# A change to a kernel

A Trainium2 kernel in Tile for eight cores. Each change is traced through the code before it is run; then its result is given, and at the end why.

## The inputs

From the reference program:

~~~python
kernel_name = 'mk_prb_d1_jaxref_r8_b8db9f'
~~~

The reference program's inputs, by name, type and shape, before any split over the cores:

~~~text
L0_attn_x: bfloat16 [4, 512, 256]
L0_attn_Wq: bfloat16 [256, 256]
L0_attn_Wk: bfloat16 [256, 16]
L0_attn_Wv: bfloat16 [256, 16]
L0_attn_Wo: bfloat16 [256, 256]
L0_attn_bo: bfloat16 [256]
L0_ffn_router_w: bfloat16 [256, 64]
L0_ffn_router_bias: bfloat16 [64]
L0_ffn_wg: bfloat16 [64, 256, 64]
L0_ffn_wu: bfloat16 [64, 256, 64]
L0_ffn_wd: bfloat16 [64, 64, 256]
L0_ffn_swg: bfloat16 [2, 256, 256]
L0_ffn_swu: bfloat16 [2, 256, 256]
L0_ffn_swd: bfloat16 [2, 256, 256]
~~~

## The kernel

This version passes the check below.

~~~python
import numpy as np
import ml_dtypes
import concourse.bass as bass
import concourse.tile as tile
from concourse import mybir
from concourse.libnrt import (
    PhysicalAddress,
    get_dma_mask_from_physical,
    logical_to_physical_core_id,
)
F32 = mybir.dt.float32
BF16 = mybir.dt.bfloat16
ALU = mybir.AluOpType
ACTF = mybir.ActivationFunctionType
AX = mybir.AxisListType
BF = ml_dtypes.bfloat16
def input_shard_spec():
    return {
        "L0_attn_x": (("core_a", "core_b"), None, None),
        "L0_attn_Wq": (None, "hbm"),
        "L0_attn_Wo": ("hbm", None),
        "L0_ffn_wg": ("hbm", None, None),
        "L0_ffn_wu": ("hbm", None, None),
        "L0_ffn_wd": ("hbm", None, None),
        "L0_ffn_swg": ("hbm", None, None),
        "L0_ffn_swu": ("hbm", None, None),
        "L0_ffn_swd": ("hbm", None, None),
    }
def _constants():
    ident = np.eye(128, dtype=BF)
    q = np.arange(128)[:, None] % 64
    k = np.arange(128)[None, :]
    ok = (k > q) & (k <= q + 64)
    first = ok & ~((np.arange(128)[:, None] < 64) & (k < 64))
    mask_q = np.stack([np.where(first, 0.0, -1e9), np.where(ok, 0.0, -1e9)], axis=1).astype(BF)
    kk = np.arange(128)[:, None]
    j = np.arange(64)[None, :]
    okt = (kk > j) & (kk <= j + 64)
    mask_t = np.stack(
        [np.where(okt & (kk >= 64), 3e38, 0.0), np.where(okt, 3e38, 0.0)], axis=1
    ).astype(BF)
    inv = np.exp(-np.log(np.float32(10000.0)) * (np.arange(0, 8, 2, dtype=np.float32) / 8)).astype(np.float32)
    pos = np.arange(512, dtype=np.float32)
    th = (pos[:, None] * inv[None, :]).astype(np.float64)
    c, s = np.cos(th), np.sin(th)
    tab = np.concatenate([c, c, -s, s], axis=1).astype(np.float32)
    tab = tab.reshape(4, 128, 16).transpose(1, 0, 2).copy()
    return ident, mask_q, mask_t, tab
def kernel(tc: tile.TileContext, ins: dict, outs: list) -> None:
    nc = tc.nc
    x, Wq, Wk, Wv, Wo, bo = (ins["L0_attn_" + n] for n in ("x", "Wq", "Wk", "Wv", "Wo", "bo"))
    rw, rb, wg, wu, wd, swg, swu, swd = (
        ins["L0_ffn_" + n]
        for n in ("router_w", "router_bias", "wg", "wu", "wd", "swg", "swu", "swd")
    )
    out = outs[0]
    ident_np, maskq_np, maskt_np, tab_np = _constants()
    ident_d = nc.inline_tensor(ident_np, name="ident_c")
    maskq_d = nc.inline_tensor(maskq_np, name="maskq_c")
    maskt_d = nc.inline_tensor(maskt_np, name="maskt_c")
    tab_d = nc.inline_tensor(tab_np, name="rope_c")
    with (
        tc.sbuf_pool(name="main", bufs=1) as mp,
        tc.sbuf_pool(name="ffn", bufs=3) as fp,
        tc.psum_pool(name="psf", bufs=2) as psf,
        tc.psum_pool(name="psa", bufs=4) as psa,
    ):
        def T(shape, dt, name):
            return mp.tile(shape, dt, name=name)
        xs = T([128, 4, 256], BF16, "xs")
        nc.sync.dma_start(xs[:], x[0].rearrange("(i p) d -> p i d", p=128))
        ident = T([128, 128], BF16, "ident")
        nc.scalar.dma_start(ident[:], ident_d[:])
        wr = T([128, 2, 64], BF16, "wr")
        par = nc.sync.partition_id() % 2
        nc.sync.dma_start(
            wr[:, :, 0:32],
            rw[:, bass.ds(par * 32, 32)].rearrange("(p k) e -> p k e", k=2),
        )
        nc.sync.dma_start(
            wr[:, :, 32:64],
            rw[:, bass.ds(32 - par * 32, 32)].rearrange("(p k) e -> p k e", k=2),
        )
        rbt = T([128, 64], BF16, "rbt")
        nc.sync.dma_start(rbt[:, 0:32], rb[bass.ds(par * 32, 32)].partition_broadcast(128))
        nc.sync.dma_start(rbt[:, 32:64], rb[bass.ds(32 - par * 32, 32)].partition_broadcast(128))
        wqk = T([128, 2, 144], BF16, "wqk")
        nc.scalar.dma_start(wqk[:, :, 0:128], Wq.rearrange("(p k) c -> p k c", k=2))
        nc.scalar.dma_start(wqk[:, :, 128:144], Wk.rearrange("(p k) c -> p k c", k=2))
        wv = T([128, 2, 16], BF16, "wv")
        nc.scalar.dma_start(wv[:], Wv.rearrange("(p k) c -> p k c", k=2))
        tab = T([128, 4, 16], F32, "tab")
        nc.scalar.dma_start(tab[:], tab_d[:])
        maskq = T([128, 2, 128], BF16, "maskq")
        nc.scalar.dma_start(maskq[:], maskq_d[:])
        maskt = T([128, 2, 64], BF16, "maskt")
        nc.scalar.dma_start(maskt[:], maskt_d[:])
        wu_s = T([128, 2, 32, 64], BF16, "wu_s")
        wg_s = T([128, 2, 32, 64], BF16, "wg_s")
        swg_s = T([128, 2, 256], BF16, "swg_s")
        swu_s = T([128, 2, 256], BF16, "swu_s")
        swd_s = T([128, 2, 256], BF16, "swd_s")
        wd_s = T([128, 16, 256], BF16, "wd_s")
        wo_s = T([128, 256], BF16, "wo_s")
        bo_b = T([128, 256], BF16, "bo_b")
        nc.sync.dma_start(swu_s[:], swu[0].rearrange("(p k) h -> p k h", k=2))
        nc.sync.dma_start(swg_s[:], swg[0].rearrange("(p k) h -> p k h", k=2))
        for k in range(2):
            nc.sync.dma_start(wu_s[:, k, :, :], wu.rearrange("e (p k) f -> k p e f", k=2)[k])
        for k in range(2):
            nc.sync.dma_start(wg_s[:, k, :, :], wg.rearrange("e (p k) f -> k p e f", k=2)[k])
        nc.sync.dma_start(bo_b[:], bo[:].partition_broadcast(128))
        nc.sync.dma_start(wo_s[:], Wo[:, :])
        nc.sync.dma_start(swd_s[:], swd[0].rearrange("(s p) d -> p s d", p=128))
        nc.sync.dma_start(wd_s[:], wd.rearrange("e (fi t) d -> (e fi) t d", fi=4))
        xnT = T([128, 2, 576], BF16, "xnT")
        qpad = T([128, 4, 8, 32], BF16, "qpad")
        kpad = T([128, 4, 4, 32], BF16, "kpad")
        kT = T([128, 576], BF16, "kT")
        vsb = T([128, 8, 20], BF16, "vsb")
        ones = T([128, 128], BF16, "ones")
        nc.gpsimd.memset(ones[:], 1.0)
        nc.gpsimd.memset(xnT[:, :, 0:64], 0.0)
        nc.gpsimd.memset(kT[:, 0:64], 0.0)
        nc.gpsimd.memset(qpad[:], 0.0)
        nc.gpsimd.memset(kpad[:], 0.0)
        nc.gpsimd.memset(kpad[:, :, :, 16:17], 1.0)
        nc.gpsimd.memset(vsb[:, :, 16:17], 1.0)
        recv = [T([128, 8, 256], BF16, f"recv{i}") for i in range(4)]
        for i in range(4):
            nc.gpsimd.memset(recv[i][:, :, :].bitcast(F32), 0.0)
        st = T([128, 4, 6], F32, "st")
        mv = T([128, 4, 2], F32, "mv")
        for i in range(4):
            nc.vector.bn_stats(st[:, i, :], xs[:, i, :])
        for i in range(4):
            nc.vector.bn_aggr(mv[:, i, :], st[:, i, :])
        rstd = T([128, 4], F32, "rstd")
        nmr = T([128, 4], F32, "nmr")
        mhalf = T([128, 4], F32, "mhalf")
        nc.gpsimd.memset(mhalf[:], -0.5)
        vpe = T([128, 4], F32, "vpe")
        nc.vector.tensor_scalar(vpe[:], mv[:, :, 1], 1e-5, None, ALU.add)
        nc.gpsimd.tensor_tensor(rstd[:], vpe[:], mhalf[:], ALU.pow)
        nc.vector.scalar_tensor_tensor(nmr[:], mv[:, :, 0], -1.0, rstd[:], ALU.mult, ALU.mult)
        xn = T([128, 4, 256], BF16, "xn")
        for i in range(4):
            nc.vector.tensor_scalar(
                xn[:, i, :], xs[:, i, :], rstd[:, i : i + 1], nmr[:, i : i + 1], ALU.mult, ALU.add
            )
        xT = T([128, 2, 512], BF16, "xT")
        for k in range(2):
            pt = psa.tile([128, 512], BF16, name="ptx", tag="sc")
            for i in range(4):
                nc.tensor.transpose(
                    pt[:, i * 128 : (i + 1) * 128],
                    xs[:, i, :].rearrange("p (d k) -> p k d", k=2)[:, k, :],
                    ident[:],
                )
            nc.scalar.copy(xT[:, k, :], pt[:])
        for k in range(2):
            pt = psa.tile([128, 512], BF16, name="ptn", tag="sc")
            for i in range(4):
                nc.tensor.transpose(
                    pt[:, i * 128 : (i + 1) * 128],
                    xn[:, i, :].rearrange("p (d k) -> p k d", k=2)[:, k, :],
                    ident[:],
                )
            nc.scalar.copy(xnT[:, k, 64:576], pt[:])
        qk = T([128, 4, 9, 16], F32, "qk")
        for ip in range(2):
            pq = psa.tile([128, 2, 144], F32, name="pq", tag="sc")
            for ii in range(2):
                i = ip * 2 + ii
                for k in range(2):
                    nc.tensor.matmul(
                        pq[:, ii, :],
                        xnT[:, k, 64 + i * 128 : 192 + i * 128],
                        wqk[:, k, :],
                        start=k == 0,
                        stop=k == 1,
                    )
            nc.scalar.copy(
                qk[:, ip * 2 : ip * 2 + 2, :, :].rearrange("p i h d -> p i (h d)"), pq[:]
            )
        pv = psa.tile([128, 8, 16], F32, name="pv", tag="sc")
        for b in range(8):
            for k in range(2):
                nc.tensor.matmul(
                    pv[:, b, :], xnT[:, k, b * 64 : b * 64 + 128], wv[:, k, :], start=k == 0, stop=k == 1
                )
        nc.scalar.copy(vsb[:, :, 0:16], pv[:])
        ra = T([128, 4, 9, 8], F32, "ra")
        rbm = T([128, 4, 9, 8], F32, "rbm")
        def tb(lo, n):
            return tab[:, :, lo : lo + n].unsqueeze(2).to_broadcast([128, 4, 9, n])
        nc.vector.tensor_tensor(ra[:], qk[:, :, :, 0:8], tb(0, 8), ALU.mult)
        nc.vector.tensor_tensor(rbm[:, :, :, 0:4], qk[:, :, :, 4:8], tb(8, 4), ALU.mult)
        nc.vector.tensor_tensor(rbm[:, :, :, 4:8], qk[:, :, :, 0:4], tb(12, 4), ALU.mult)
        nc.vector.tensor_tensor(qpad[:, :, :, 0:8], ra[:, :, 0:8, :], rbm[:, :, 0:8, :], ALU.add)
        nc.gpsimd.tensor_copy(qpad[:, :, :, 8:16], qk[:, :, 0:8, 8:16])
        kr = T([128, 4, 16], F32, "kr")
        nc.vector.tensor_tensor(kr[:, :, 0:8], ra[:, :, 8, :], rbm[:, :, 8, :], ALU.add)
        nc.vector.tensor_copy(kr[:, :, 8:16], qk[:, :, 8, 8:16])
        nc.vector.tensor_scalar(
            kpad[:, :, :, 0:16],
            kr[:].unsqueeze(2).to_broadcast([128, 4, 4, 16]),
            0.25, None, ALU.mult,
        )
        def transpose_q(name):
            qT = T([128, 2, 512], BF16, name)
            for j in range(2):
                pt = psa.tile([128, 512], BF16, name="ptq", tag="sc")
                for i in range(4):
                    nc.tensor.transpose(
                        pt[:, i * 128 : (i + 1) * 128],
                        qpad[:, i, 4 * j : 4 * j + 4, :].rearrange("p h d -> p (h d)"),
                        ident[:],
                    )
                nc.scalar.copy(qT[:, j, :], pt[:])
            return qT
        pt = psa.tile([128, 512], BF16, name="ptk", tag="sc")
        for i in range(4):
            nc.tensor.transpose(
                pt[:, i * 128 : (i + 1) * 128], kpad[:, i, :, :].rearrange("p r d -> p (r d)"), ident[:]
            )
        nc.scalar.copy(kT[:, 64:576], pt[:])
        qT1 = transpose_q("qT1")
        for ip in range(2):
            for g in range(4):
                ps = psa.tile([128, 2, 2, 128], F32, name="ps", tag="sc")
                if ip == 0:
                    mk = maskq[:].unsqueeze(2).to_broadcast([128, 2, 2, 128])
                else:
                    mk = maskq[:, 1:2, :].unsqueeze(2).to_broadcast([128, 2, 2, 128])
                nc.tensor.matmul(ps[:], ident[:], mk, start=True, stop=False, skip_group_check=True)
                for ii in range(2):
                    i = ip * 2 + ii
                    for j in range(2):
                        for bb in range(2):
                            b = 2 * i + bb
                            nc.tensor.matmul(
                                ps[bb * 64 : bb * 64 + 64, ii, j, :],
                                qT1[32 * g : 32 * g + 32, j, b * 64 : b * 64 + 64],
                                kT[32 * g : 32 * g + 32, b * 64 : b * 64 + 128],
                                start=False,
                                stop=True,
                                skip_group_check=True,
                            )
                nc.vector.tensor_reduce(
                    qpad[:, ip * 2 : ip * 2 + 2, g::4, 16],
                    ps[:],
                    axis=AX.X,
                    op=ALU.max,
                    negate=True,
                )
        qT2 = transpose_q("qT2")
        PT = T([128, 8, 4, 2, 64], BF16, "PT")
        for bq in range(2):
            for g in range(4):
                ps = psa.tile([128, 4, 2, 64], F32, name="pst", tag="sc")
                for bi in range(4):
                    b = bq * 4 + bi
                    nc.tensor.matmul(
                        ps[:, bi, :, :],
                        kT[32 * g : 32 * g + 32, b * 64 : b * 64 + 128],
                        qT2[32 * g : 32 * g + 32, :, b * 64 : b * 64 + 64],
                        start=True,
                        stop=True,
                    )
                nc.scalar.activation(PT[:, bq * 4 : bq * 4 + 4, g, :, :], ps[:], ACTF.Exp)
            lo = bq * 4
            if bq == 0:
                nc.vector.tensor_tensor(
                    PT[:, 0, :, :, :].rearrange("p g j q -> p (g j) q"),
                    PT[:, 0, :, :, :].rearrange("p g j q -> p (g j) q"),
                    maskt[:, 0:1, :].to_broadcast([128, 8, 64]),
                    ALU.min,
                )
                lo = 1
            nb = bq * 4 + 4 - lo
            pr = PT[:, lo : lo + nb, :, :, :].rearrange("p b g j q -> p (b g j) q")
            nc.vector.tensor_tensor(
                pr, pr, maskt[:, 1:2, :].to_broadcast([128, nb * 8, 64]), ALU.min
            )
        asb = T([128, 4, 8, 16], BF16, "asb")
        for ip in range(2):
            po = psa.tile([128, 2, 8, 17], F32, name="po", tag="sc")
            for ii in range(2):
                i = ip * 2 + ii
                for h in range(8):
                    for bb in range(2):
                        b = 2 * i + bb
                        nc.tensor.matmul(
                            po[bb * 64 : bb * 64 + 64, ii, h, :],
                            PT[:, b, h % 4, h // 4, :],
                            vsb[:, b, 0:17],
                            start=True,
                            stop=True,
                        )
            rec = T([128, 2, 8], F32, f"rec{ip}")
            nc.vector.reciprocal(rec[:], po[:, :, :, 16])
            nc.vector.tensor_tensor(
                asb[:, ip * 2 : ip * 2 + 2, :, :],
                po[:, :, :, 0:16],
                rec[:].unsqueeze(3).to_broadcast([128, 2, 8, 16]),
                ALU.mult,
            )
        aT = T([128, 512], BF16, "aT")
        pt = psa.tile([128, 512], BF16, name="pta", tag="sc")
        for i in range(4):
            nc.tensor.transpose(
                pt[:, i * 128 : (i + 1) * 128], asb[:, i, :, :].rearrange("p h d -> p (h d)"), ident[:]
            )
        nc.scalar.copy(aT[:], pt[:])
        plg = psa.tile([128, 5, 64], F32, name="plg", tag="sc")
        for k in range(2):
            nc.tensor.matmul(plg[:, 4, :], ones[:], wr[:, k, :], start=k == 0, stop=k == 1)
        for i in range(4):
            for k in range(2):
                nc.tensor.matmul(
                    plg[:, i, :], xT[:, k, i * 128 : (i + 1) * 128], wr[:, k, :], start=k == 0, stop=k == 1
                )
        S4 = [128, 4, 64]
        lg = T(S4, F32, "lg")
        lb = T(S4, F32, "lb")
        cs = T([128, 64], F32, "cs")
        nc.vector.tensor_copy(cs[:], plg[:, 4, :])
        for i in range(4):
            nc.vector.tensor_scalar(lb[:, i, :], cs[:], nmr[:, i : i + 1], None, ALU.mult)
            nc.vector.scalar_tensor_tensor(
                lg[:, i, :], plg[:, i, :], rstd[:, i : i + 1], lb[:, i, :], ALU.mult, ALU.add
            )
        nc.vector.tensor_tensor(lb[:], lg[:], rbt[:].unsqueeze(1).to_broadcast(S4), ALU.add)
        m8 = T([128, 4, 8], F32, "m8")
        for i in range(4):
            nc.vector.max(m8[:, i, :], lb[:, i, :])
        lmax = T([128, 4], F32, "lmax")
        nc.vector.tensor_reduce(lmax[:], lg[:], axis=AX.X, op=ALU.max)
        nc.vector.tensor_tensor(lg[:], lg[:], lmax[:].unsqueeze(2).to_broadcast(S4), ALU.subtract)
        ex = T(S4, F32, "ex")
        nc.scalar.activation(ex[:], lg[:], ACTF.Exp)
        nc.vector.tensor_tensor(lb[:], lb[:], m8[:, :, 3:4].to_broadcast(S4), ALU.is_ge)
        nc.vector.tensor_tensor(ex[:], ex[:], lb[:], ALU.mult)
        den = T([128, 4], F32, "den")
        nc.vector.tensor_reduce(den[:], ex[:], axis=AX.X, op=ALU.add)
        nc.vector.reciprocal(den[:], den[:])
        cdup = T([128, 4, 32, 4], BF16, "cdup")
        for i in range(4):
            nc.vector.tensor_scalar(
                cdup[:, i, :, :],
                ex[:, i, 0:32].unsqueeze(2).to_broadcast([128, 32, 4]),
                den[:, i : i + 1], None, ALU.mult,
            )
        cT = T([128, 512], BF16, "cT")
        pt = psa.tile([128, 512], BF16, name="ptc", tag="sc")
        for i in range(4):
            nc.tensor.transpose(
                pt[:, i * 128 : (i + 1) * 128], cdup[:, i, :, :].rearrange("p e f -> p (e f)"), ident[:]
            )
        nc.scalar.copy(cT[:], pt[:])
        xh = T([128, 4, 256], F32, "xh")
        boh = T([128, 256], F32, "boh")
        nc.gpsimd.tensor_scalar(boh[:], bo_b[:], 0.5, None, ALU.mult)
        for i in range(4):
            nc.gpsimd.tensor_scalar(xh[:, i, :], xs[:, i, :], 0.5, None, ALU.mult)
            nc.gpsimd.tensor_tensor(xh[:, i, :], xh[:, i, :], boh[:], ALU.add)
        hT = T([128, 18, 512], BF16, "hT")
        for t in range(18):
            pg = psf.tile([128, 512], F32, name="pg", tag="g")
            pu = psf.tile([128, 512], F32, name="pu", tag="u")
            for dst, wr_, ws in ((pg, wg_s, swg_s), (pu, wu_s, swu_s)):
                for k in range(2):
                    if t < 2:
                        lhs = ws[:, k, t * 128 : (t + 1) * 128]
                    else:
                        lhs = wr_[:, k, :, :].rearrange("p e (fi t) -> p (e fi) t", fi=4)[:, :, t - 2]
                    nc.tensor.matmul(dst[:], lhs, xnT[:, k, 64:576], start=k == 0, stop=k == 1)
            sg = fp.tile([128, 512], BF16, name="sg", tag="sg")
            nc.scalar.activation(sg[:], pg[:], ACTF.Silu)
            if t >= 2:
                sc = fp.tile([128, 512], BF16, name="sgc", tag="sgc")
                nc.gpsimd.tensor_tensor(sc[:], sg[:], cT[:], ALU.mult)
                sg = sc
            nc.vector.tensor_tensor(hT[:, t, :], sg[:], pu[:], ALU.mult)
        with tc.collective(
            replica_groups=[list(range(8))],
            shared_outs=[r[:] for r in recv],
            sems=4,
        ) as cc:
            for i in range(4):
                po = psa.tile([128, 256], F32, name="pout", tag="sc")
                sl = slice(i * 128, (i + 1) * 128)
                nc.tensor.matmul(po[:], aT[:, sl], wo_s[:], start=True, stop=False)
                for t in range(18):
                    w = swd_s[:, t, :] if t < 2 else wd_s[:, t - 2, :]
                    nc.tensor.matmul(po[:], hT[:, t, sl], w, start=False, stop=t == 17)
                nc.vector.tensor_tensor(recv[i][:, 0, :], po[:], xh[:, i, :], ALU.add)
            for arm in tc.SwitchCoreId([mybir.EngineType.Pool], n=128):
                rank = arm.logical % 8
                if rank == 0:
                    cc.wait_entry_barrier(synchronizes=[recv[3][:, 1:8, :]])
                    for i in range(4):
                        inc = 0
                        for r in range(1, 8):
                            src = logical_to_physical_core_id(arm.logical + r, arm.node_id_4)
                            inc += bin(get_dma_mask_from_physical(src, arm.pa.phys)).count("1")
                        cc.wait_inc(cc.sems[i], inc, acquire=[recv[i][:, 1:8, :]])
                else:
                    dst = logical_to_physical_core_id(arm.logical - rank, arm.node_id_4)
                    pa = PhysicalAddress.from_phys(dst, node_id=arm.node_id_4)
                    mask = get_dma_mask_from_physical(arm.pa.phys, dst)
                    for i in range(4):
                        cc.remote_dma(
                            recv[i][:, rank, :],
                            recv[i][:, 0, :],
                            remote_sem=cc.sems[i],
                            pid=pa.pnc,
                            routing_id=pa.rid,
                            dma_engine_mask=mask,
                        )
        outv = out.rearrange("c (i p) d -> i p c d", p=128)
        for i in range(4):
            fin = T([128, 4, 256], BF16, f"fin{i}")
            r2 = recv[i][:].rearrange("p (c s) d -> p c s d", s=2)
            nc.vector.tensor_tensor(fin[:], r2[:, :, 0, :], r2[:, :, 1, :], ALU.add)
            nc.sync.dma_start(outv[i], fin[:])
~~~

## The check

Each version is built for the chip and then run in the instruction-level simulator with its race detector on. The run must end, and the outputs must be finite and agree with the reference within bounds. A version can fail by a data race, a semaphore race, a deadlock, NaN or inf, wrong values, a read of memory that it has not written, or a refusal by the build. The simulator fills memory that was never written with NaN and refuses most reads of bytes that still belong to an earlier tile. Tile gives a tile its slot at its first write; tiles of one tag take their slots in the order in which the code first writes them, while other ready work may be reordered; a deadlock over slots is found when the kernel is built. The race detector takes semaphore waits and drains, with what follows from them, as order. Queue order serves between TensorE's matmuls and transposes, except in the row-tile case below; on another engine it does not order a compute instruction's write after an earlier compute instruction's read, whatever the distance. It also counts as data races, when nothing orders them, two engines on one PSUM bank and 32-partition quadrant, reads included; two matmuls from different row tiles of one tiling mode into one bank and quadrant; and two Pool instructions in which different Q7 cores both read or both write the same 16 partitions, the cores being counted from each operand's start partition. A wait on an engine's compute instruction covers its earlier compute instructions. Most reads of SBUF or PSUM bytes last written under another tensor's name are refused, padding included.

## Change 1, to the kernel above

~~~diff
--- before.py
+++ after.py
@@ -27,25 +27,26 @@
         "L0_ffn_swd": ("hbm", None, None),
     }
 def _constants():
-    ident = np.eye(128, dtype=BF)
+    ident = np.eye(128, dtype=np.float32)
     q = np.arange(128)[:, None] % 64
     k = np.arange(128)[None, :]
     ok = (k > q) & (k <= q + 64)
-    first = ok & ~((np.arange(128)[:, None] < 64) & (k < 64))
-    mask_q = np.stack([np.where(first, 0.0, -1e9), np.where(ok, 0.0, -1e9)], axis=1).astype(BF)
+    first = ok & (k >= 64)
+    mask_q = np.concatenate([np.where(first, 0.0, -1e9), np.where(ok, 0.0, -1e9)], axis=1)
     kk = np.arange(128)[:, None]
     j = np.arange(64)[None, :]
     okt = (kk > j) & (kk <= j + 64)
-    mask_t = np.stack(
+    mask_t = np.concatenate(
         [np.where(okt & (kk >= 64), 3e38, 0.0), np.where(okt, 3e38, 0.0)], axis=1
-    ).astype(BF)
+    )
+    packed = np.concatenate([ident, mask_q, mask_t], axis=1).astype(BF)
     inv = np.exp(-np.log(np.float32(10000.0)) * (np.arange(0, 8, 2, dtype=np.float32) / 8)).astype(np.float32)
     pos = np.arange(512, dtype=np.float32)
     th = (pos[:, None] * inv[None, :]).astype(np.float64)
     c, s = np.cos(th), np.sin(th)
     tab = np.concatenate([c, c, -s, s], axis=1).astype(np.float32)
     tab = tab.reshape(4, 128, 16).transpose(1, 0, 2).copy()
-    return ident, mask_q, mask_t, tab
+    return packed, tab
 def kernel(tc: tile.TileContext, ins: dict, outs: list) -> None:
     nc = tc.nc
     x, Wq, Wk, Wv, Wo, bo = (ins["L0_attn_" + n] for n in ("x", "Wq", "Wk", "Wv", "Wo", "bo"))
@@ -54,23 +55,31 @@
         for n in ("router_w", "router_bias", "wg", "wu", "wd", "swg", "swu", "swd")
     )
     out = outs[0]
-    ident_np, maskq_np, maskt_np, tab_np = _constants()
-    ident_d = nc.inline_tensor(ident_np, name="ident_c")
-    maskq_d = nc.inline_tensor(maskq_np, name="maskq_c")
-    maskt_d = nc.inline_tensor(maskt_np, name="maskt_c")
+    packed_np, tab_np = _constants()
+    packed_d = nc.inline_tensor(packed_np, name="packed_c")
     tab_d = nc.inline_tensor(tab_np, name="rope_c")
     with (
         tc.sbuf_pool(name="main", bufs=1) as mp,
         tc.sbuf_pool(name="ffn", bufs=3) as fp,
-        tc.psum_pool(name="psf", bufs=2) as psf,
+        tc.psum_pool(name="psf", bufs=4) as psf,
         tc.psum_pool(name="psa", bufs=4) as psa,
     ):
         def T(shape, dt, name):
             return mp.tile(shape, dt, name=name)
         xs = T([128, 4, 256], BF16, "xs")
         nc.sync.dma_start(xs[:], x[0].rearrange("(i p) d -> p i d", p=128))
-        ident = T([128, 128], BF16, "ident")
-        nc.scalar.dma_start(ident[:], ident_d[:])
+        consts = T([128, 512], BF16, "consts")
+        nc.scalar.dma_start(consts[:], packed_d[:])
+        ident = consts[:, 0:128]
+        maskq = consts[:, 128:384].rearrange("p (s k) -> p s k", s=2)
+        maskt = consts[:, 384:512].rearrange("p (s q) -> p s q", s=2)
+        wqk = T([128, 2, 144], BF16, "wqk")
+        nc.scalar.dma_start(wqk[:, :, 0:128], Wq.rearrange("(p k) c -> p k c", k=2))
+        nc.scalar.dma_start(wqk[:, :, 128:144], Wk.rearrange("(p k) c -> p k c", k=2))
+        wv = T([128, 2, 16], BF16, "wv")
+        nc.scalar.dma_start(wv[:], Wv.rearrange("(p k) c -> p k c", k=2))
+        tab = T([128, 4, 16], F32, "tab")
+        nc.scalar.dma_start(tab[:], tab_d[:])
         wr = T([128, 2, 64], BF16, "wr")
         par = nc.sync.partition_id() % 2
         nc.sync.dma_start(
@@ -81,54 +90,56 @@
             wr[:, :, 32:64],
             rw[:, bass.ds(32 - par * 32, 32)].rearrange("(p k) e -> p k e", k=2),
         )
-        rbt = T([128, 64], BF16, "rbt")
-        nc.sync.dma_start(rbt[:, 0:32], rb[bass.ds(par * 32, 32)].partition_broadcast(128))
-        nc.sync.dma_start(rbt[:, 32:64], rb[bass.ds(32 - par * 32, 32)].partition_broadcast(128))
-        wqk = T([128, 2, 144], BF16, "wqk")
-        nc.scalar.dma_start(wqk[:, :, 0:128], Wq.rearrange("(p k) c -> p k c", k=2))
-        nc.scalar.dma_start(wqk[:, :, 128:144], Wk.rearrange("(p k) c -> p k c", k=2))
-        wv = T([128, 2, 16], BF16, "wv")
-        nc.scalar.dma_start(wv[:], Wv.rearrange("(p k) c -> p k c", k=2))
-        tab = T([128, 4, 16], F32, "tab")
-        nc.scalar.dma_start(tab[:], tab_d[:])
-        maskq = T([128, 2, 128], BF16, "maskq")
-        nc.scalar.dma_start(maskq[:], maskq_d[:])
-        maskt = T([128, 2, 64], BF16, "maskt")
-        nc.scalar.dma_start(maskt[:], maskt_d[:])
-        wu_s = T([128, 2, 32, 64], BF16, "wu_s")
-        wg_s = T([128, 2, 32, 64], BF16, "wg_s")
         swg_s = T([128, 2, 256], BF16, "swg_s")
         swu_s = T([128, 2, 256], BF16, "swu_s")
         swd_s = T([128, 2, 256], BF16, "swd_s")
-        wd_s = T([128, 16, 256], BF16, "wd_s")
+        wu_s = [T([128, 2, 16, 64], BF16, f"wu_s{a}") for a in range(2)]
+        wg_s = [T([128, 2, 16, 64], BF16, f"wg_s{a}") for a in range(2)]
+        wd_s = [T([128, 8, 256], BF16, f"wd_s{a}") for a in range(2)]
         wo_s = T([128, 256], BF16, "wo_s")
         bo_b = T([128, 256], BF16, "bo_b")
+        rbt = T([128, 64], BF16, "rbt")
         nc.sync.dma_start(swu_s[:], swu[0].rearrange("(p k) h -> p k h", k=2))
+        def load_up(dst, src, a):
+            for k in range(2):
+                nc.sync.dma_start(
+                    dst[a][:, k, :, :],
+                    src[a * 16 : a * 16 + 16].rearrange("e (p k) f -> k p e f", k=2)[k],
+                )
+        load_up(wu_s, wu, 0)
+        nc.sync.dma_start(rbt[:, 0:32], rb[bass.ds(par * 32, 32)].partition_broadcast(128))
+        nc.sync.dma_start(rbt[:, 32:64], rb[bass.ds(32 - par * 32, 32)].partition_broadcast(128))
+        load_up(wu_s, wu, 1)
+        nc.sync.dma_start(bo_b[:], bo[:].partition_broadcast(128))
         nc.sync.dma_start(swg_s[:], swg[0].rearrange("(p k) h -> p k h", k=2))
-        for k in range(2):
-            nc.sync.dma_start(wu_s[:, k, :, :], wu.rearrange("e (p k) f -> k p e f", k=2)[k])
-        for k in range(2):
-            nc.sync.dma_start(wg_s[:, k, :, :], wg.rearrange("e (p k) f -> k p e f", k=2)[k])
-        nc.sync.dma_start(bo_b[:], bo[:].partition_broadcast(128))
+        load_up(wg_s, wg, 0)
+        load_up(wg_s, wg, 1)
         nc.sync.dma_start(wo_s[:], Wo[:, :])
         nc.sync.dma_start(swd_s[:], swd[0].rearrange("(s p) d -> p s d", p=128))
-        nc.sync.dma_start(wd_s[:], wd.rearrange("e (fi t) d -> (e fi) t d", fi=4))
+        for a in range(2):
+            nc.sync.dma_start(
+                wd_s[a][:],
+                wd[a * 16 : a * 16 + 16].rearrange("e (fi t) d -> (e fi) t d", fi=8),
+            )
         xnT = T([128, 2, 576], BF16, "xnT")
         qpad = T([128, 4, 8, 32], BF16, "qpad")
         kpad = T([128, 4, 4, 32], BF16, "kpad")
+        mpad = T([128, 8, 4, 32], BF16, "mpad")
         kT = T([128, 576], BF16, "kT")
         vsb = T([128, 8, 20], BF16, "vsb")
         ones = T([128, 128], BF16, "ones")
+        mhalf = T([128, 4], F32, "mhalf")
+        warm = T([128, 4], F32, "warm")
+        nc.gpsimd.memset(mhalf[:], -0.5)
+        nc.scalar.activation(warm[:], mhalf[:], ACTF.Exp)
         nc.gpsimd.memset(ones[:], 1.0)
         nc.gpsimd.memset(xnT[:, :, 0:64], 0.0)
         nc.gpsimd.memset(kT[:, 0:64], 0.0)
-        nc.gpsimd.memset(qpad[:], 0.0)
-        nc.gpsimd.memset(kpad[:], 0.0)
-        nc.gpsimd.memset(kpad[:, :, :, 16:17], 1.0)
         nc.gpsimd.memset(vsb[:, :, 16:17], 1.0)
-        recv = [T([128, 8, 256], BF16, f"recv{i}") for i in range(4)]
-        for i in range(4):
-            nc.gpsimd.memset(recv[i][:, :, :].bitcast(F32), 0.0)
+        nc.vector.memset(qpad[:], 0.0)
+        nc.vector.memset(kpad[:], 0.0)
+        nc.vector.memset(mpad[:], 0.0)
+        nc.vector.memset(kpad[:, :, :, 16:17], 1.0)
         st = T([128, 4, 6], F32, "st")
         mv = T([128, 4, 2], F32, "mv")
         for i in range(4):
@@ -137,8 +148,6 @@
             nc.vector.bn_aggr(mv[:, i, :], st[:, i, :])
         rstd = T([128, 4], F32, "rstd")
         nmr = T([128, 4], F32, "nmr")
-        mhalf = T([128, 4], F32, "mhalf")
-        nc.gpsimd.memset(mhalf[:], -0.5)
         vpe = T([128, 4], F32, "vpe")
         nc.vector.tensor_scalar(vpe[:], mv[:, :, 1], 1e-5, None, ALU.add)
         nc.gpsimd.tensor_tensor(rstd[:], vpe[:], mhalf[:], ALU.pow)
@@ -155,16 +164,24 @@
                 nc.tensor.transpose(
                     pt[:, i * 128 : (i + 1) * 128],
                     xs[:, i, :].rearrange("p (d k) -> p k d", k=2)[:, k, :],
-                    ident[:],
+                    ident,
                 )
             nc.scalar.copy(xT[:, k, :], pt[:])
+        plg = psa.tile([128, 5, 64], F32, name="plg", tag="sc")
+        for k in range(2):
+            nc.tensor.matmul(plg[:, 4, :], ones[:], wr[:, k, :], start=k == 0, stop=k == 1)
+        for i in range(4):
+            for k in range(2):
+                nc.tensor.matmul(
+                    plg[:, i, :], xT[:, k, i * 128 : (i + 1) * 128], wr[:, k, :], start=k == 0, stop=k == 1
+                )
         for k in range(2):
             pt = psa.tile([128, 512], BF16, name="ptn", tag="sc")
             for i in range(4):
                 nc.tensor.transpose(
                     pt[:, i * 128 : (i + 1) * 128],
                     xn[:, i, :].rearrange("p (d k) -> p k d", k=2)[:, k, :],
-                    ident[:],
+                    ident,
                 )
             nc.scalar.copy(xnT[:, k, 64:576], pt[:])
         qk = T([128, 4, 9, 16], F32, "qk")
@@ -190,6 +207,48 @@
                     pv[:, b, :], xnT[:, k, b * 64 : b * 64 + 128], wv[:, k, :], start=k == 0, stop=k == 1
                 )
         nc.scalar.copy(vsb[:, :, 0:16], pv[:])
+        S4 = [128, 4, 64]
+        lg = T(S4, F32, "lg")
+        lb = T(S4, F32, "lb")
+        m8 = T([128, 4, 8], F32, "m8")
+        nlmax = T([128, 4], F32, "nlmax")
+        ex = T(S4, F32, "ex")
+        den = T([128, 4], F32, "den")
+        cdup = T([128, 4, 2, 16, 8], BF16, "cdup")
+        nc.vector.tensor_tensor(
+            lb[:], plg[:, 4:5, :].to_broadcast(S4), nmr[:].unsqueeze(2).to_broadcast(S4), ALU.mult
+        )
+        nc.vector.tensor_tensor(lg[:], plg[:, 0:4, :], rstd[:].unsqueeze(2).to_broadcast(S4), ALU.mult)
+        nc.vector.tensor_tensor(lg[:], lg[:], lb[:], ALU.add)
+        nc.vector.tensor_tensor(lb[:], lg[:], rbt[:].unsqueeze(1).to_broadcast(S4), ALU.add)
+        nc.vector.tensor_reduce(nlmax[:], lg[:], axis=AX.X, op=ALU.max, negate=True)
+        for i in range(4):
+            nc.vector.max(m8[:, i, :], lb[:, i, :])
+        for i in range(4):
+            nc.scalar.activation(ex[:, i, :], lg[:, i, :], ACTF.Exp, bias=nlmax[:, i : i + 1])
+        for i in range(4):
+            nc.vector.scalar_tensor_tensor(
+                ex[:, i, :], lb[:, i, :], m8[:, i, 3:4], ex[:, i, :], ALU.is_ge, ALU.mult,
+                accum_out=den[:, i : i + 1],
+            )
+        nc.vector.reciprocal(den[:], den[:])
+        for i in range(4):
+            dst = cdup[:, i, :, :, :].rearrange("p a e f -> p (a e) f")
+            src = ex[:, i, 0:32].unsqueeze(2).to_broadcast([128, 32, 8])
+            if i < 2:
+                nc.vector.tensor_scalar(dst, src, den[:, i : i + 1], None, ALU.mult)
+            else:
+                nc.scalar.activation(dst, src, ACTF.Copy, scale=den[:, i : i + 1])
+        cT = [T([128, 512], BF16, f"cT{a}") for a in range(2)]
+        def router_transpose(a):
+            pt = psa.tile([128, 512], BF16, name="ptc", tag="sc")
+            for i in range(4):
+                nc.tensor.transpose(
+                    pt[:, i * 128 : (i + 1) * 128],
+                    cdup[:, i, a, :, :].rearrange("p e f -> p (e f)"),
+                    ident,
+                )
+            nc.scalar.copy(cT[a][:], pt[:])
         ra = T([128, 4, 9, 8], F32, "ra")
         rbm = T([128, 4, 9, 8], F32, "rbm")
         def tb(lo, n):
@@ -207,195 +266,165 @@
             kr[:].unsqueeze(2).to_broadcast([128, 4, 4, 16]),
             0.25, None, ALU.mult,
         )
-        def transpose_q(name):
-            qT = T([128, 2, 512], BF16, name)
-            for j in range(2):
-                pt = psa.tile([128, 512], BF16, name="ptq", tag="sc")
-                for i in range(4):
-                    nc.tensor.transpose(
-                        pt[:, i * 128 : (i + 1) * 128],
-                        qpad[:, i, 4 * j : 4 * j + 4, :].rearrange("p h d -> p (h d)"),
-                        ident[:],
-                    )
-                nc.scalar.copy(qT[:, j, :], pt[:])
-            return qT
         pt = psa.tile([128, 512], BF16, name="ptk", tag="sc")
         for i in range(4):
             nc.tensor.transpose(
-                pt[:, i * 128 : (i + 1) * 128], kpad[:, i, :, :].rearrange("p r d -> p (r d)"), ident[:]
+                pt[:, i * 128 : (i + 1) * 128], kpad[:, i, :, :].rearrange("p r d -> p (r d)"), ident
             )
         nc.scalar.copy(kT[:, 64:576], pt[:])
-        qT1 = transpose_q("qT1")
-        for ip in range(2):
-            for g in range(4):
-                ps = psa.tile([128, 2, 2, 128], F32, name="ps", tag="sc")
-                if ip == 0:
-                    mk = maskq[:].unsqueeze(2).to_broadcast([128, 2, 2, 128])
-                else:
-                    mk = maskq[:, 1:2, :].unsqueeze(2).to_broadcast([128, 2, 2, 128])
-                nc.tensor.matmul(ps[:], ident[:], mk, start=True, stop=False, skip_group_check=True)
-                for ii in range(2):
-                    i = ip * 2 + ii
-                    for j in range(2):
-                        for bb in range(2):
-                            b = 2 * i + bb
-                            nc.tensor.matmul(
-                                ps[bb * 64 : bb * 64 + 64, ii, j, :],
-                                qT1[32 * g : 32 * g + 32, j, b * 64 : b * 64 + 64],
-                                kT[32 * g : 32 * g + 32, b * 64 : b * 64 + 128],
-                                start=False,
-                                stop=True,
-                                skip_group_check=True,
-                            )
-                nc.vector.tensor_reduce(
-                    qpad[:, ip * 2 : ip * 2 + 2, g::4, 16],
-                    ps[:],
-                    axis=AX.X,
-                    op=ALU.max,
-                    negate=True,
-                )
-        qT2 = transpose_q("qT2")
-        PT = T([128, 8, 4, 2, 64], BF16, "PT")
-        for bq in range(2):
-            for g in range(4):
-                ps = psa.tile([128, 4, 2, 64], F32, name="pst", tag="sc")
-                for bi in range(4):
-                    b = bq * 4 + bi
-                    nc.tensor.matmul(
-                        ps[:, bi, :, :],
+        qT1 = [T([128, 4, 128], BF16, f"qT1{h}") for h in range(2)]
+        qT2 = [T([128, 4, 128], BF16, f"qT2{h}") for h in range(2)]
+        def qh(i, j):
+            return qpad[:, i, 4 * j : 4 * j + 4, :].rearrange("p h d -> p (h d)")
+        for hf in range(2):
+            pt = psa.tile([128, 4, 2, 64], BF16, name="ptq", tag="sc")
+            for ii in range(2):
+                for j in range(2):
+                    nc.tensor.transpose(pt[:, 2 * ii : 2 * ii + 2, j, :], qh(hf * 2 + ii, j), ident)
+            nc.scalar.copy(qT1[hf][:], pt[:].rearrange("p b j q -> p b (j q)"))
+        PT = [T([128, 4, 128], BF16, f"PT{b}") for b in range(8)]
+        asb = T([128, 8, 4, 16], BF16, "asb")
+        aT = T([128, 512], BF16, "aT")
+        def score_max(hf):
+            for bi in range(4):
+                b = hf * 4 + bi
+                ps = psa.tile([128, 4, 128], F32, name="ps", tag="sc")
+                s = 0 if b == 0 else 1
+                nc.tensor.matmul(
+                    ps[:], ident, maskq[:, s : s + 1, :].to_broadcast([128, 4, 128]),
+                    start=True, stop=False, skip_group_check=True,
+                )
+                for g in range(4):
+                    nc.tensor.matmul(
+                        ps[:, g, :],
+                        qT1[hf][32 * g : 32 * g + 32, bi, :],
                         kT[32 * g : 32 * g + 32, b * 64 : b * 64 + 128],
-                        qT2[32 * g : 32 * g + 32, :, b * 64 : b * 64 + 64],
-                        start=True,
-                        stop=True,
-                    )
-                nc.scalar.activation(PT[:, bq * 4 : bq * 4 + 4, g, :, :], ps[:], ACTF.Exp)
-            lo = bq * 4
-            if bq == 0:
+                        start=False, stop=True, skip_group_check=True,
+                    )
+                nc.vector.tensor_reduce(mpad[:, b, :, 16], ps[:], axis=AX.X, op=ALU.max, negate=True)
+        def fold_max(hf):
+            pt = psa.tile([128, 4, 2, 64], F32, name="ptm", tag="sc")
+            for ii in range(2):
+                for j in range(2):
+                    nc.tensor.matmul(
+                        pt[:, 2 * ii : 2 * ii + 2, j, :], qh(hf * 2 + ii, j), ident,
+                        start=True, stop=False, skip_group_check=True,
+                    )
+            for bi in range(4):
+                nc.tensor.matmul(
+                    pt[:, bi, :, :],
+                    mpad[:, hf * 4 + bi, :, :].rearrange("p g d -> p (g d)"),
+                    ident, start=False, stop=True, skip_group_check=True,
+                )
+            nc.scalar.copy(qT2[hf][:], pt[:].rearrange("p b j q -> p b (j q)"))
+        def probs(hf):
+            for bi in range(4):
+                b = hf * 4 + bi
+                ps = psa.tile([128, 4, 128], F32, name="pst", tag="sc")
+                for g in range(4):
+                    nc.tensor.matmul(
+                        ps[:, g, :],
+                        kT[32 * g : 32 * g + 32, b * 64 : b * 64 + 128],
+                        qT2[hf][32 * g : 32 * g + 32, bi, :],
+                        start=True, stop=True,
+                    )
+                nc.scalar.activation(PT[b][:], ps[:], ACTF.Exp)
+                s = 0 if b == 0 else 1
+                pr = PT[b][:].rearrange("p g (j q) -> p (g j) q", j=2)
                 nc.vector.tensor_tensor(
-                    PT[:, 0, :, :, :].rearrange("p g j q -> p (g j) q"),
-                    PT[:, 0, :, :, :].rearrange("p g j q -> p (g j) q"),
-                    maskt[:, 0:1, :].to_broadcast([128, 8, 64]),
-                    ALU.min,
-                )
-                lo = 1
-            nb = bq * 4 + 4 - lo
-            pr = PT[:, lo : lo + nb, :, :, :].rearrange("p b g j q -> p (b g j) q")
-            nc.vector.tensor_tensor(
-                pr, pr, maskt[:, 1:2, :].to_broadcast([128, nb * 8, 64]), ALU.min
-            )
-        asb = T([128, 4, 8, 16], BF16, "asb")
-        for ip in range(2):
-            po = psa.tile([128, 2, 8, 17], F32, name="po", tag="sc")
-            for ii in range(2):
-                i = ip * 2 + ii
-                for h in range(8):
-                    for bb in range(2):
-                        b = 2 * i + bb
-                        nc.tensor.matmul(
-                            po[bb * 64 : bb * 64 + 64, ii, h, :],
-                            PT[:, b, h % 4, h // 4, :],
-                            vsb[:, b, 0:17],
-                            start=True,
-                            stop=True,
-                        )
-            rec = T([128, 2, 8], F32, f"rec{ip}")
+                    pr, pr, maskt[:, s : s + 1, :].to_broadcast([128, 8, 64]), ALU.min
+                )
+        def attend(hf):
+            po = psa.tile([128, 4, 4, 17], F32, name="po", tag="sc")
+            for bi in range(4):
+                b = hf * 4 + bi
+                for g in range(4):
+                    nc.tensor.matmul(
+                        po[:, bi, g, :], PT[b][:, g, :], vsb[:, b, 0:17], start=True, stop=True
+                    )
+            rec = T([128, 4, 4], F32, f"rec{hf}")
             nc.vector.reciprocal(rec[:], po[:, :, :, 16])
             nc.vector.tensor_tensor(
-                asb[:, ip * 2 : ip * 2 + 2, :, :],
+                asb[:, hf * 4 : hf * 4 + 4, :, :],
                 po[:, :, :, 0:16],
-                rec[:].unsqueeze(3).to_broadcast([128, 2, 8, 16]),
+                rec[:].unsqueeze(3).to_broadcast([128, 4, 4, 16]),
                 ALU.mult,
             )
-        aT = T([128, 512], BF16, "aT")
-        pt = psa.tile([128, 512], BF16, name="pta", tag="sc")
-        for i in range(4):
-            nc.tensor.transpose(
-                pt[:, i * 128 : (i + 1) * 128], asb[:, i, :, :].rearrange("p h d -> p (h d)"), ident[:]
-            )
-        nc.scalar.copy(aT[:], pt[:])
-        plg = psa.tile([128, 5, 64], F32, name="plg", tag="sc")
-        for k in range(2):
-            nc.tensor.matmul(plg[:, 4, :], ones[:], wr[:, k, :], start=k == 0, stop=k == 1)
-        for i in range(4):
-            for k in range(2):
-                nc.tensor.matmul(
-                    plg[:, i, :], xT[:, k, i * 128 : (i + 1) * 128], wr[:, k, :], start=k == 0, stop=k == 1
-                )
-        S4 = [128, 4, 64]
-        lg = T(S4, F32, "lg")
-        lb = T(S4, F32, "lb")
-        cs = T([128, 64], F32, "cs")
-        nc.vector.tensor_copy(cs[:], plg[:, 4, :])
-        for i in range(4):
-            nc.vector.tensor_scalar(lb[:, i, :], cs[:], nmr[:, i : i + 1], None, ALU.mult)
-            nc.vector.scalar_tensor_tensor(
-                lg[:, i, :], plg[:, i, :], rstd[:, i : i + 1], lb[:, i, :], ALU.mult, ALU.add
-            )
-        nc.vector.tensor_tensor(lb[:], lg[:], rbt[:].unsqueeze(1).to_broadcast(S4), ALU.add)
-        m8 = T([128, 4, 8], F32, "m8")
-        for i in range(4):
-            nc.vector.max(m8[:, i, :], lb[:, i, :])
-        lmax = T([128, 4], F32, "lmax")
-        nc.vector.tensor_reduce(lmax[:], lg[:], axis=AX.X, op=ALU.max)
-        nc.vector.tensor_tensor(lg[:], lg[:], lmax[:].unsqueeze(2).to_broadcast(S4), ALU.subtract)
-        ex = T(S4, F32, "ex")
-        nc.scalar.activation(ex[:], lg[:], ACTF.Exp)
-        nc.vector.tensor_tensor(lb[:], lb[:], m8[:, :, 3:4].to_broadcast(S4), ALU.is_ge)
-        nc.vector.tensor_tensor(ex[:], ex[:], lb[:], ALU.mult)
-        den = T([128, 4], F32, "den")
-        nc.vector.tensor_reduce(den[:], ex[:], axis=AX.X, op=ALU.add)
-        nc.vector.reciprocal(den[:], den[:])
-        cdup = T([128, 4, 32, 4], BF16, "cdup")
-        for i in range(4):
-            nc.vector.tensor_scalar(
-                cdup[:, i, :, :],
-                ex[:, i, 0:32].unsqueeze(2).to_broadcast([128, 32, 4]),
-                den[:, i : i + 1], None, ALU.mult,
-            )
-        cT = T([128, 512], BF16, "cT")
-        pt = psa.tile([128, 512], BF16, name="ptc", tag="sc")
-        for i in range(4):
-            nc.tensor.transpose(
-                pt[:, i * 128 : (i + 1) * 128], cdup[:, i, :, :].rearrange("p e f -> p (e f)"), ident[:]
-            )
-        nc.scalar.copy(cT[:], pt[:])
+            pa = psa.tile([128, 4, 64], F32, name="pa", tag="sc")
+            for bi in range(4):
+                for j in range(2):
+                    nc.tensor.matmul(
+                        pa[64 * j : 64 * j + 64, bi, :],
+                        asb[:, hf * 4 + bi, :, :].rearrange("p g d -> p (g d)"),
+                        ident[:, 64 * j : 64 * j + 64],
+                        start=True, stop=True,
+                    )
+            nc.scalar.copy(aT[:, hf * 256 : hf * 256 + 256], pa[:].rearrange("p b q -> p (b q)"))
+        score_max(0)
+        score_max(1)
+        fold_max(0)
+        probs(0)
+        fold_max(1)
+        probs(1)
+        attend(0)
+        attend(1)
+        router_transpose(0)
+        router_transpose(1)
         xh = T([128, 4, 256], F32, "xh")
         boh = T([128, 256], F32, "boh")
+        recv = [T([128, 8, 256], BF16, f"recv{i}") for i in range(4)]
         nc.gpsimd.tensor_scalar(boh[:], bo_b[:], 0.5, None, ALU.mult)
         for i in range(4):
             nc.gpsimd.tensor_scalar(xh[:, i, :], xs[:, i, :], 0.5, None, ALU.mult)
             nc.gpsimd.tensor_tensor(xh[:, i, :], xh[:, i, :], boh[:], ALU.add)
-        hT = T([128, 18, 512], BF16, "hT")
+        for i in range(4):
+            nc.gpsimd.memset(recv[i][:, :, :].bitcast(F32), 0.0)
+        def lhs(ws, sh, t, k):
+            if t < 2:
+                return sh[:, k, t * 128 : (t + 1) * 128]
+            a, tt = divmod(t - 2, 8)
+            return ws[a][:, k, :, :].rearrange("p e (fi t) -> p (e fi) t", fi=8)[:, :, tt]
+        uT = [T([128, 512], BF16, f"uT{t}") for t in range(18)]
+        hT = [T([128, 512], BF16, f"hT{t}") for t in range(18)]
         for t in range(18):
-            pg = psf.tile([128, 512], F32, name="pg", tag="g")
-            pu = psf.tile([128, 512], F32, name="pu", tag="u")
-            for dst, wr_, ws in ((pg, wg_s, swg_s), (pu, wu_s, swu_s)):
-                for k in range(2):
-                    if t < 2:
-                        lhs = ws[:, k, t * 128 : (t + 1) * 128]
-                    else:
-                        lhs = wr_[:, k, :, :].rearrange("p e (fi t) -> p (e fi) t", fi=4)[:, :, t - 2]
-                    nc.tensor.matmul(dst[:], lhs, xnT[:, k, 64:576], start=k == 0, stop=k == 1)
-            sg = fp.tile([128, 512], BF16, name="sg", tag="sg")
-            nc.scalar.activation(sg[:], pg[:], ACTF.Silu)
+            pu = psf.tile([128, 512], F32, name="pu", tag="f")
+            for k in range(2):
+                nc.tensor.matmul(pu[:], lhs(wu_s, swu_s, t, k), xnT[:, k, 64:576], start=k == 0, stop=k == 1)
+            nc.scalar.copy(uT[t][:], pu[:])
             if t >= 2:
-                sc = fp.tile([128, 512], BF16, name="sgc", tag="sgc")
-                nc.gpsimd.tensor_tensor(sc[:], sg[:], cT[:], ALU.mult)
-                sg = sc
-            nc.vector.tensor_tensor(hT[:, t, :], sg[:], pu[:], ALU.mult)
+                nc.gpsimd.tensor_tensor(uT[t][:], uT[t][:], cT[(t - 2) // 8][:], ALU.mult)
         with tc.collective(
             replica_groups=[list(range(8))],
             shared_outs=[r[:] for r in recv],
             sems=4,
         ) as cc:
-            for i in range(4):
-                po = psa.tile([128, 256], F32, name="pout", tag="sc")
-                sl = slice(i * 128, (i + 1) * 128)
-                nc.tensor.matmul(po[:], aT[:, sl], wo_s[:], start=True, stop=False)
+            pos = [psa.tile([128, 256], F32, name=f"pout{i}", tag="sc") for i in range(4)]
+            def down(i, t):
+                w = swd_s[:, t, :] if t < 2 else wd_s[(t - 2) // 8][:, (t - 2) % 8, :]
+                nc.tensor.matmul(
+                    pos[i][:], hT[t][:, i * 128 : i * 128 + 128], w, start=t == 0, stop=False
+                )
+            for t in range(18):
+                pg = psf.tile([128, 512], F32, name="pg", tag="f")
+                for k in range(2):
+                    nc.tensor.matmul(pg[:], lhs(wg_s, swg_s, t, k), xnT[:, k, 64:576], start=k == 0, stop=k == 1)
+                sg = fp.tile([128, 512], BF16, name="sg", tag="sg")
+                nc.scalar.activation(sg[:], pg[:], ACTF.Silu)
+                nc.vector.tensor_tensor(hT[t][:], sg[:], uT[t][:], ALU.mult)
+                if t >= 2:
+                    down(0, t - 2)
+            def project(i):
+                nc.tensor.matmul(
+                    pos[i][:], aT[:, i * 128 : i * 128 + 128], wo_s[:], start=False, stop=True
+                )
+                nc.vector.tensor_tensor(recv[i][:, 0, :], pos[i][:], xh[:, i, :], ALU.add)
+            down(0, 16)
+            down(0, 17)
+            project(0)
+            for i in range(1, 4):
                 for t in range(18):
-                    w = swd_s[:, t, :] if t < 2 else wd_s[:, t - 2, :]
-                    nc.tensor.matmul(po[:], hT[:, t, sl], w, start=False, stop=t == 17)
-                nc.vector.tensor_tensor(recv[i][:, 0, :], po[:], xh[:, i, :], ALU.add)
+                    down(i, t)
+                project(i)
             for arm in tc.SwitchCoreId([mybir.EngineType.Pool], n=128):
                 rank = arm.logical % 8
                 if rank == 0:
~~~

### Trace

**Step 1. The diff in order.**
- `_constants`: identity, maskq and maskt are joined into one [128, 512] array; `first = ok & (k >= 64)` applies to all rows.
- Pools: `psf` goes from 2 bufs × tags g, u to 4 bufs × tag f. `psa` is unchanged.
- Loads: `consts` is viewed as `ident`, `maskq`, `maskt`. wu, wg and wd are split by 16 experts, wd with fi=8. The order is changed.
- Memsets: `mpad` is new, some memsets move to VectorE, and recv is cleared later.
- Router: moved up, with `nlmax` bias, `accum_out` and two `cT` tiles.
- Attention: per-block `ps`, with all four g in one tile. The max goes to `mpad` and is folded in by matmul. `attend` and `pa` are rebuilt.
- FFN: an up pass into `uT`, a gate pass into `hT`, four `pos` accumulators, and `project` last.

**Step 2. Constants.** The columns are 128 + 256 + 128 = 512, and the view slices are 0:128, 128:384 and 384:512. Concatenating two [128,128] masks gives s outermost within a row, which matches `"p (s k) -> p s k"`. maskt is 2×64, also a match. In the new score tile, partition is (j q) for one block, so `q = arange % 64` fits both halves. s=0 is used only for b=0, where all 64 queries of both j halves lack keys below 64. The changed `first` is right. All bytes come from one DMA into `consts`.

**Step 3. PSUM space and slots.** 4 banks for f plus 4 for sc makes 8, the whole memory. `ps` [128,4,128] F32 is 2048 bytes, one bank; `ptm` and `pst` are the same. Can the four `pos` tiles block? pos[0] is first written by `down(0, 0)` at t=2, pos[1] only after `project(0)`. The prior sc tiles all have readers that do not depend on pos. The f tiles release after the `uT` copy or the Silu. No cycle appears.

**Step 4. Weights.** For a=0, `e (fi t) d -> (e fi) t d` with fi=8 gives 16·8 = 128 partitions and t=8. `lhs` at t=2 gives a=0, tt=0; at t=9, a=0, tt=7; at t=17, a=1, tt=7. Hidden row (e, fi, tt) matches wd, and cdup repeats each expert 8 times, so cT[a] rows agree. `cT[(t - 2) // 8]` picks 0 for t=2..9 and 1 for t=10..17. These indices hold.

**Step 5. Router.** `lb` takes one PSUM input (`plg[:, 4:5]`) and nmr from SBUF; `lg` does likewise, so the one-PSUM-input rule holds. Exp with bias −max, then the is_ge mask times ex summed into den, equals the old sequence. The plg groups start and stop one after another, each complete before the next starts, so cleared bits do no harm.

**Step 6. Score matmuls and row tiles.** The old loop took `ps` inside `for g`, so every K=32 matmul into one bank used one row group 32g. The new one:
`ps[:, g, :], qT1[hf][32 * g : 32 * g + 32, bi, :], kT[32 * g : 32 * g + 32, ...]`
for g = 0..3 into one `ps`. For b=0: g=0 uses array rows 0–31 and writes columns 0–127; g=1 uses rows 32–63 and columns 128–255; g=3 uses rows 96–127 and columns 384–511. Outputs span partitions 0–127, so all four quadrants of one bank are shared.

Are they in one tiling mode? Each has K=32 and M=128, so yes: 32-row tiles, full column width. Does something order them? The leading mask matmul has K=128, comes before all four, and separates none of them. Every instruction between is TensorE, and no semaphore wait lies between them. The Trainium skill's PSUM page states that different row tiles cannot access the same bank at once and that two such TensorE writes raise a collision; software must keep them apart. Disjoint columns do not help, since the guard unit is bank × quadrant. For two writes of one tiling mode into one bank and quadrant, queue order is accepted only within a row tile. Tile adds queue order only between two TensorE instructions. The pair g=0, g=1 of b=0 is therefore unordered, and it recurs at b=4 and b=7.

**Step 7. probs.** `ps[:, g, :]` from `kT[32 * g ...]` and `qT2[hf][32 * g ...]` has the same form: four row tiles, one bank `pst`. It is a second place for the same conflict.

**Step 8. fold_max bits.** Four matmuls use `start=True` in one bank, for (ii,j) = (0,0), (0,1), (1,0), (1,1). By the PSUM page each start clears the has_written bits over the whole bank on the quadrants written, keeping data. After the fourth, only the columns of bi=2,3 with j=1 have bits set. Then `pt[:, bi, :, :]` with `start=False` writes 128 columns per bi. For bi=0 all bits are clear, so the write replaces the query values with the mpad transpose: zeros on the query rows and −max on row 16. bi=2 keeps its query only for j=1, since j=0 is overwritten. So qT2 loses q in six of the eight (bi, j) parts, and the probabilities become exp(−max) regardless of the key. That is finite in ordinary cases and numerically wrong: a second, independent fault, visible at the comparison.

**Step 9. attend.** `po[:, bi, g, :]` uses K=128, a full row tile, with single start/stop groups: clean. `pa[64 * j : ...]` uses K=128 and column tiles 0 and 64, so the writes are in different quadrants of one bank and different column tiles; that is allowed. Row 64j + 16g + d equals head (4j+g), so `aT` keeps the old order.

**Step 10. Down projection.** Each pos[i] starts at t=0 and stops in `project`, each in its own bank, so one start per bank: the sum holds. `recv` memsets on Pool precede the `[:, 0, :]` write by a tracked dependency and still precede the collective. The receive waits are unchanged.

**Step 11. Build rules.** `pt[:, 2 * ii : 2 * ii + 2, j, :]` is [128,2,64] against a [128,128] operand: 128 elements each. The bf16 transpose has runs of 64, even and 4-byte aligned, so elements land properly. Whether the builder objects to the unequal dimension count is not shown in the printed lines.

**Step 12. Weighing.** Two faults stand. The row-tile conflict in `score_max` is met first, at the first block, and holds on every schedule, because nothing but queue order separates g=0 from g=1. The lost query bits in `fold_max` come later and would show only as wrong values. The forecast is a data race on a PSUM bank.

Verdict before the run: it fails with a data race (chance of passing: 3 in 100).

### Result

The version failed with a data race.

~~~text
concourse.bass_interp.WorkerRaceCondition: Worker process crashed during simulation: 1 (exit code 1), 2 (exit code 1), 3 (exit code 1), 4 (exit code 1), 5 (exit code 1), 6 (exit code 1), 7 (exit code 1), 8 (exit code 1)
Worker 1 raised bass_rust.PsumBankConflict: PSUM bank conflict (core 0): PE WRITE(ps_332) and the earlier PE WRITE(ps_332) both use PSUM bank 5, partitions 0-31, and nothing orders them: the earlier instruction is PE instruction #160 and engine PE is only synchronized with PE instructions through #140. PSUM collision: two Tensor Engine matmuls from different row tiles (stationary operands at SBUF partitions 0 and 32, tiling mode 32x128) write the same PSUM bank quadrant (partitions 0-127 and 0-127) without ordering. The PE array runs different row tiles of one tiling mode concurrently; on trn2 [cut]
Prior Instruction I-334 :  PE Matmult out=[dt.float32@ps_332_set:[[512, 128], [1, 128]]] in=[dt.bfloat16@kT_155_set:[[576, 32], [1, 128]], dt.bfloat16@qT10_306_set:[[512, 32], [1, 128]]] start_tensor_calc=False stop_tensor_calc=True tile_size=(32, 128) tile_position=(0, 0) ldweights=False  layer=timed_kernel
Current Instruction I-335 :  PE Matmult out=[dt.float32@ps_332_set+128:[[512, 128], [1, 128]]] in=[dt.bfloat16@kT_155_set+18432:[[576, 32], [1, 128]], dt.bfloat16@qT10_306_set+16384:[[512, 32], [1, 128]]] start_tensor_calc=False stop_tensor_calc=True tile_size=(32, 128) tile_position=(32, 0) ldweights=False  layer=timed_kernel
Prior Instruction Traceback:
File "kernel.py", line 363, in kernel
score_max(0)
File "kernel.py", line 298, in score_max
nc.tensor.matmul(
~~~

## Trying a fix

Step 6 found this fault: ps_332 is block 0's `ps`, I-334 is g=0 (tile position (0, 0)) and I-335 is g=1 ((32, 0)), both in bank 5, ordered only by queue. The patch also mends step 7's twin in `probs` and step 8's cleared bits.

~~~diff
--- before.py
+++ after.py
@@ -283,24 +283,30 @@
                     nc.tensor.transpose(pt[:, 2 * ii : 2 * ii + 2, j, :], qh(hf * 2 + ii, j), ident)
             nc.scalar.copy(qT1[hf][:], pt[:].rearrange("p b j q -> p b (j q)"))
-        PT = [T([128, 4, 128], BF16, f"PT{b}") for b in range(8)]
+        PT = [T([128, 4, 4, 128], BF16, f"PT{h}") for h in range(2)]
         asb = T([128, 8, 4, 16], BF16, "asb")
         aT = T([128, 512], BF16, "aT")
         def score_max(hf):
-            for bi in range(4):
-                b = hf * 4 + bi
+            for g in range(4):
                 ps = psa.tile([128, 4, 128], F32, name="ps", tag="sc")
-                s = 0 if b == 0 else 1
-                nc.tensor.matmul(
-                    ps[:], ident, maskq[:, s : s + 1, :].to_broadcast([128, 4, 128]),
+                nc.tensor.matmul(
+                    ps[:], ident, maskq[:, 1:2, :].to_broadcast([128, 4, 128]),
                     start=True, stop=False, skip_group_check=True,
                 )
-                for g in range(4):
-                    nc.tensor.matmul(
-                        ps[:, g, :],
+                if hf == 0:
+                    nc.tensor.matmul(
+                        ps[:, 0, :], ident, maskq[:, 0, :],
+                        start=False, stop=False, skip_group_check=True,
+                    )
+                for bi in range(4):
+                    b = hf * 4 + bi
+                    nc.tensor.matmul(
+                        ps[:, bi, :],
                         qT1[hf][32 * g : 32 * g + 32, bi, :],
                         kT[32 * g : 32 * g + 32, b * 64 : b * 64 + 128],
                         start=False, stop=True, skip_group_check=True,
                     )
-                nc.vector.tensor_reduce(mpad[:, b, :, 16], ps[:], axis=AX.X, op=ALU.max, negate=True)
+                nc.vector.tensor_reduce(
+                    mpad[:, hf * 4 : hf * 4 + 4, g, 16], ps[:], axis=AX.X, op=ALU.max, negate=True
+                )
         def fold_max(hf):
             pt = psa.tile([128, 4, 2, 64], F32, name="ptm", tag="sc")
@@ -309,5 +315,5 @@
                     nc.tensor.matmul(
                         pt[:, 2 * ii : 2 * ii + 2, j, :], qh(hf * 2 + ii, j), ident,
-                        start=True, stop=False, skip_group_check=True,
+                        start=ii == 0 and j == 0, stop=False, skip_group_check=True,
                     )
             for bi in range(4):
@@ -319,17 +325,18 @@
             nc.scalar.copy(qT2[hf][:], pt[:].rearrange("p b j q -> p b (j q)"))
         def probs(hf):
-            for bi in range(4):
-                b = hf * 4 + bi
+            for g in range(4):
                 ps = psa.tile([128, 4, 128], F32, name="pst", tag="sc")
-                for g in range(4):
-                    nc.tensor.matmul(
-                        ps[:, g, :],
+                for bi in range(4):
+                    b = hf * 4 + bi
+                    nc.tensor.matmul(
+                        ps[:, bi, :],
                         kT[32 * g : 32 * g + 32, b * 64 : b * 64 + 128],
                         qT2[hf][32 * g : 32 * g + 32, bi, :],
                         start=True, stop=True,
                     )
-                nc.scalar.activation(PT[b][:], ps[:], ACTF.Exp)
-                s = 0 if b == 0 else 1
-                pr = PT[b][:].rearrange("p g (j q) -> p (g j) q", j=2)
+                nc.scalar.activation(PT[hf][:, :, g, :], ps[:], ACTF.Exp)
+            for bi in range(4):
+                s = 0 if hf * 4 + bi == 0 else 1
+                pr = PT[hf][:, bi, :, :].rearrange("p g (j q) -> p (g j) q", j=2)
                 nc.vector.tensor_tensor(
                     pr, pr, maskt[:, s : s + 1, :].to_broadcast([128, 8, 64]), ALU.min
@@ -341,5 +348,5 @@
                 for g in range(4):
                     nc.tensor.matmul(
-                        po[:, bi, g, :], PT[b][:, g, :], vsb[:, b, 0:17], start=True, stop=True
+                        po[:, bi, g, :], PT[hf][:, bi, g, :], vsb[:, b, 0:17], start=True, stop=True
                     )
             rec = T([128, 4, 4], F32, f"rec{hf}")
~~~

Each score bank now holds one g over four blocks, so one 32-row tile. Block 0 takes both masks; their zeros meet where `first` holds. In `fold_max` one start clears the bank, three writes land on clear bits, and the `mpad` products add. Tile counts and SBUF totals are unchanged. The risks left are the overwrite on clear bits and the router's untested `accum_out`. A pass is likelier than not. Chance of passing: 77 in 100.

The patched version passed the check.

The run confirms that the patched version ends within bounds, with the overwrite on clear bits working; it was not run on a chip. The patch cures the fault. "Tile counts ... are unchanged" holds for PSUM only: `PT` goes from eight tiles to two of the same total bytes. Four mask matmuls are added, and each block's `ALU.min` now waits for all four g exponentials. The `probs` and `fold_max` hunks were not tested alone.

## Why change 1 failed

The deciding rule is in the message and on the Trainium skill's PSUM page: different row tiles of one tiling mode may not write one bank and quadrant concurrently. The check likewise excepts row tiles from queue order. Before the change, `ps` and `pst` were taken inside `for g`, which gave each bank one row group of 32-row matmuls.

The hidden second fault has its own rule: a start clears the written-bits of the whole bank on the quadrants it writes, and a later matmul without start overwrites where they are clear.

A chip would be harmed: the page measured error 1004 at four or more fp32 columns per matmul, and these write 128.

The trace in hindsight. The forecast before the run was right, and step 6 decided it. Step 11 left a doubt whether the builder accepts the three-dimensional `pt` output. The failing version was built and reached `score_max(0)` in the simulator, and the patched version keeps those output patterns, so they are accepted. The same goes for the slot deadlock weighed in step 3. Step 7's conflict in `pst` was not reached in the failing run. Step 8's cleared bits recount correctly, six of eight (bi, j) parts lost, but were not reached either; the patched version lacks that fault through `start=ii == 0 and j == 0`.

To carry over. When a loop over operand slices of fewer than 128 partitions is moved inside one PSUM tile, check that matmuls from different row tiles of one tiling mode do not write one bank and quadrant unless a semaphore wait or other true order separates them. TensorE queue order does not separate them, even at disjoint columns.
